# A change to a kernel

A Trainium2 kernel in raw Bass. Each change is traced through the code before it is run; then its result is given, and at the end why.

## The inputs

The reference program's inputs, by name, type and shape:

~~~text
x: float32 [2048, 256]
adj: float32 [2048, 2048]
L0_gnn_weight: float32 [256, 256]
L2_gnn_Wq: float32 [256, 256]
L2_gnn_bq: float32 [256]
L2_gnn_Wk: float32 [256, 256]
L2_gnn_bk: float32 [256]
L2_gnn_Wv: float32 [256, 256]
L2_gnn_bv: float32 [256]
L3_gnn_Wks: float32 [8, 256, 64]
L3_gnn_Wqs: float32 [8, 256, 64]
L3_gnn_Wvs: float32 [8, 256, 64]
L3_gnn_Wo: float32 [8, 64, 256]
~~~

## The kernel

This version passes the check below. Parts that the changes do not touch are left out, as marked.

~~~python
import concourse.bass as bass
from concourse import mybir
from contextlib import ExitStack
F32 = mybir.dt.float32
F32R = mybir.dt.float32r
I32 = mybir.dt.int32
ALU = mybir.AluOpType
ACT = mybir.ActivationFunctionType
AX = mybir.AxisListType
P = 128
N = 2048
D = 256
TILES = N // P
DC = D // P
BLK = 512
CHUNKS = N // BLK
SUB = BLK // P
HELD = 4
HEADS = 8
KD = 64
HK = HEADS * KD
LN_EPS = 1e-5
EDGE_EPS = 1e-12
ATT_SCALE = float(D) ** -0.5
HEAD_SCALE = float(KD) ** -0.5
IDENTITY_BIAS = 0.01
MASK_VAL = 1e16
LOWEST = -3.0e38
Z_LAG = 3
FLAG_STEPS = 10
NORMS_BOUND = (1e8 / (D * HEAD_SCALE)) ** 2
def active(t, lag, count=TILES):
    return not isinstance(t, int) or lag <= t < count + lag
def wait(eng, sem, value):
    if not isinstance(value, int) or value > 0:
        eng.wait_ge(sem, value)
def own_instruction(eng, held):
    eng.sem_inc(held, 1)
def over_tiles(eng, step, lag=0, count=TILES, peel=2, slots=2, tail=0):
    for t in range(peel):
        step(t, t % slots)
    with eng.Fori(peel // slots, (count - tail) // slots) as group:
        for s in range(slots):
            step(group * slots + s, s)
    for t in range(count - tail, count + lag):
        step(t, t % slots)
def loaded(t, s, slots=2):
    return (t - s) * (16 // slots) + 16
def tile_cols(t):
    return bass.ds(t * P, P)
def f32(ap):
    return ap.bitcast(F32)
def build(nc, x, xT, adj, adjT, adj_diag, w0, wqT, bq, wkT, bk, wvT, bv, hwk, hwq, hwv, hwvT, hwo, hwo_rows,
          ident_in, out):
    with ExitStack() as ctx:
        def sb(name, shape, dt=F32):
            return ctx.enter_context(nc.sbuf_tensor(name, shape, dt))
        def sem(name):
            return ctx.enter_context(nc.semaphore(name))
        X = sb("X", [P, TILES, D])
        XT = sb("XT", [P, DC, N])
        opA_hi = sb("opA_hi", [P, TILES, D], F32R)
        opA_lo = sb("opA_lo", [P, TILES, D], F32R)
        with nc.sbuf_tensor("opB_hi", [P, TILES, D], F32R) as opB_hi, \
                nc.sbuf_tensor("opB_lo", [P, TILES, D], F32R) as opB_lo, \
                nc.sbuf_tensor("edges", [P, CHUNKS, BLK], F32R) as edges:
            pass
        X2 = sb("X2", [P, TILES, D])
        incidences = sb("incidences", [P, 2, N])
        heads = sb("heads", [P, N])
        keyT_hi = sb("keyT_hi", [P, DC, N], F32R)
        keyT_lo = sb("keyT_lo", [P, DC, N], F32R)
        raw = sb("raw", [P, 2, N])
        part_hi = sb("part_hi", [P, CHUNKS, BLK], F32R)
        part_lo = sb("part_lo", [P, CHUNKS, BLK], F32R)
        w0_sb = sb("w0_sb", [P, DC, D])
        wqT_sb = sb("wqT_sb", [P, DC, D])
        wkT_sb = sb("wkT_sb", [P, DC, D])
        wvT_sb = sb("wvT_sb", [P, DC, D])
        bq_sb = sb("bq_sb", [P, DC])
        bk_sb = sb("bk_sb", [P, DC])
        bv_sb = sb("bv_sb", [P, D])
        stage = sb("stage", [P, 2, HK * D // P])
        wvo_sb = sb("wvo_sb", [P, DC, D])
        ident = sb("ident", [P, P])
        ident_r = sb("ident_r", [P, P], F32R)
        ones = sb("ones", [P, P])
        ones_r = sb("ones_r", [P, 1], F32R)
# ... lines 89 to 102 left out
        redge = sb("redge", [P, TILES])
# ... lines 104 to 115 left out
        xT_tile = sb("xT_tile", [P, 2, DC, P])
# ... lines 117 to 131 left out
        psum = ctx.enter_context(nc.psum_tensor("psum", [P, 8, BLK], F32))
# ... lines 133 to 142 left out
        held_columns = bank[0][:, 0:2]
        edges_flat = edges[:, :, :].rearrange("p q n -> p (q n)")
        xw_out = [bank[(v + 2) % 4][:, 0:D] for v in range(4)]
        wvo_out = [bank[3][:, c * D:(c + 1) * D] for c in range(DC)]
        totals = bank[2][0:1, 0:4]
        acc_weighted = [wide[:, s, 0:D] for s in range(2)]
        rc_out = [wide[:, 2 + s, 0:P] for s in range(2)]
        inc = [incidences[:, k, :] for k in range(2)]
        HALF = N // 2
        xT_out1 = bank[0][:, 0:D].rearrange("p (c q) -> p c q", c=DC)
        key_out = bank[1][:, 0:D].rearrange("p (c q) -> p c q", c=DC)
        value_out = bank[2][:, 0:D]
        q_out = bank[3][:, 0:D].rearrange("p (c q) -> p c q", c=DC)
        xT_out2 = bank[3][:, D:2 * D].rearrange("p (c q) -> p c q", c=DC)
        attended = bank[2][:, 0:D]
        mixed = bank[2][:, D:2 * D]
        mixed_last = wide[:, 0, 0:D]
        def mixed_of(u):
            return mixed_last if isinstance(u, int) and u >= TILES - 3 else mixed
        ident_in_sem, x_in = sem("ident_in"), [sem(f"x_in{k}") for k in range(2)]
        xT_in, w_in, stage_vo_in, stage_qk_in = (sem(n) for n in ("xT_in", "w_in", "stage_vo_in", "stage_qk_in"))
        row_in = [sem(f"row_in{s}") for s in range(4)]
        row_summed, row_counted = sem("row_summed"), sem("row_counted")
        held_lo_done, held_summed, held_row, held_column, held_taken = (
            sem(n) for n in ("held_lo", "held_summed", "held_row", "held_column", "held_taken"))
        dve_held, pe_held = sem("dve_held"), sem("pe_held")
        consts, ones_ready, ident_ready = sem("consts"), sem("ones_ready"), sem("ident_ready")
        xw_done, wvo_ps, wvo_ready = sem("xw_done"), sem("wvo_ps"), sem("wvo_ready")
        norms_done, degree_step, flag_step = sem("norms_done"), sem("degree_step"), sem("flag_step")
        deg1_done, dinv_done, rcount_done = sem("deg1_done"), sem("dinv_done"), sem("rcount_done")
        z_hi, z_lo, totals_done = sem("z_hi"), sem("z_lo"), sem("totals_done")
        def named(prefix, names):
            return {n: sem(f"{prefix}_{n}") for n in names.split()}
        L0 = named("l0", "in0 in1 hi lo chunk_used acc branch y stats mv veps rstd xn")
        L1 = named("l1", "in0 in1 rc_diag rc_ps heads inc acc y stats mv veps rstd xn rows "
                         "signs xT_ps xT xT_all key_ps key_hi key_lo value_ps value value_hi value_lo")
        L2 = named("l2", "in0 in1 q_ps qf q_hi q_lo scores masked mx nmax exp tr_ps w_hi w_lo attended "
                         "rsum y stats mv veps rstd xn rows xT_ps xT xT_all mixed "
                         "y3 stats3 mv3 veps3 rstd3 out stored0 stored1")
        G = named("l3", "weights key_ps key_hi key_lo value_ps value_hi value_lo adj_in q_ps qf q_hi q_lo "
                        "scores penalty taken masked mx exp tr_ps w_hi w_lo attended rsum head head_t_ps head_t mixed "
                        "added stats mv veps rstd normed stored0 stored1 zeroed")
        head_wq, head_wk, head_wv = (stage[:, 0, k * DC * KD:(k + 1) * DC * KD].rearrange("p (c k) -> p c k", c=DC)
                                     for k in range(3))
        head_wo = stage[0:KD, 1, 0:D]
        head_key_hi, head_key_lo = keyT_hi[0:KD, 0, :], keyT_lo[0:KD, 0, :]
        head_value_hi, head_value_lo = opA_hi[:, :, 0:KD], opA_lo[:, :, 0:KD]
        head_qf, head_q_hi, head_q_lo = qf[0:KD, 0, :], q_hi[0:KD, 0, :], q_lo[0:KD, 0, :]
        head_key_out = wide[0:KD, :, :]
        head_value_out = [bank[2 + k][:, :].rearrange("p (t k) -> p t k", t=TILES // 2) for k in range(2)]
        head_q_out = bank[3][0:KD, 0:P]
        head_attended = bank[2][:, 0:KD]
        head_padded = vf[:, 0:P]
        head_T_out, head_T = bank[3][:, 0:P], qf[:, 1, :]
        head_mixed = bank[2][:, 0:D]
        scores_sb, adj_sb = raw[:, 0, :], raw[:, 1, :]
        def needed(eng):
            eng.wait_ge(flag_step, FLAG_STEPS)
            return eng.value_load(flag_int[0:1, 0:1], min_val=0, max_val=2 * N * N + 1) >= 1
        def heads_and_tiles(eng, per_head, per_tile):
            with eng.Fori(0, HEADS) as h:
                per_head(h)
                with eng.Fori(0, TILES) as t:
                    per_tile(h * TILES + t, t)
        def operand_tiles(t, s):
            if not isinstance(t, int) or t > HELD + 2:
                return [(t - Z_LAG, (s - Z_LAG) % 4)]
            return [(v, v) for v in {HELD: (0,), HELD + 1: (1,), HELD + 2: (2, 3)}.get(t, ())]
        def next_split(t, s):
            if not isinstance(t, int) or HELD + 2 <= t < TILES:
                return [(t - HELD, s, q) for q in range(CHUNKS)]
            return [(0, 0, q) for q in range(CHUNKS)] if t == 0 else [None] * CHUNKS
        def late_split(t):
            return [(1, 1, q) for q in range(CHUNKS) if t == q + 1] if isinstance(t, int) else []
        def score_order(u):
            return (0, 2, 1, 3) if isinstance(u, int) and u == 0 else range(CHUNKS)
# ... lines 219 to 222 left out
        def _(sp):
            def rows(t, s):
                wait(sp, row_summed, t - 3)
                wait(sp, row_counted, t - 3)
                held = isinstance(t, int) and t < HELD
                sp.dma_start(row_slot[s], (adjT if held else adj)[tile_cols(t), :]).then_inc(row_in[s], 16)
            over_tiles(sp, rows, peel=4, slots=4)
            def blocks0(n, s):
                if isinstance(n, int) and n < 2:
                    sp.wait_ge(row_summed, TILES - 3 + n)
                    sp.wait_ge(row_counted, TILES - 3 + n)
                wait(sp, L0["lo"], (n - 1) * CHUNKS)
                sp.dma_start(raw[:, s, :], adjT[tile_cols(n + HELD), :]).then_inc(L0[f"in{s}"], 16)
                if isinstance(n, int) and n < 2:
                    sp.wait_ge(row_summed, TILES - 1 + n)
                    sp.wait_ge(row_counted, TILES - 1 + n)
                    half = slice(n * TILES // 2, (n + 1) * TILES // 2)
                    sp.dma_start(X[:, half, :], x[:, half, :]).then_inc(x_in[n], 16)
                if isinstance(n, int) and n == 1:
                    for dst, src in later_weights:
                        sp.dma_start(dst, src).then_inc(w_in, 16)
            over_tiles(sp, blocks0, count=TILES - HELD)
            def blocks1(t, s):
                if isinstance(t, int) and t < 2:
                    sp.wait_ge(L0["lo"], (TILES - HELD - 1 + t) * CHUNKS)
                wait(sp, L1["inc"], (t - 1) * 2)
                wait(sp, L1["signs"], t - 1)
                sp.dma_start(raw[:, s, :], adjT[tile_cols(t), :]).then_inc(L1[f"in{s}"], 16)
            over_tiles(sp, blocks1)
            def attention(t, s):
                if active(t, 4):
                    u = t - 4
                    sp.wait_ge(L2["out"], u + 1)
                    sp.dma_start(out[tile_cols(u), :], out_tile[:, s, :]).then_inc(L2[f"stored{s}"], 16)
                if active(t, 0):
                    if isinstance(t, int) and t < 2:
                        sp.wait_ge(L1["inc"], (TILES - 1 + t) * 2)
                        sp.wait_ge(L1["signs"], TILES - 1 + t)
                    wait(sp, L2["tr_ps"], (t - 1) * CHUNKS)
                    sp.dma_start(raw[:, s, :], adj[tile_cols(t), :]).then_inc(L2[f"in{s}"], 16)
            over_tiles(sp, attention, lag=4, peel=4)
            for s in range(2):
                sp.wait_ge(L2[f"stored{s}"], 16 * TILES // 2)
            with sp.If(needed(sp)):
                def weights(h):
                    sp.wait_ge(G["added"], h * TILES + 1)
                    for dst, src in ((head_wq, hwq), (head_wk, hwk), (head_wv, hwv)):
                        sp.dma_start(dst, src.rearrange("p (c h k) -> p c h k", c=DC, h=HEADS)[:, :, h, :])\
                            .then_inc(G["weights"], 16)
                    sp.dma_start(head_wo, hwo_rows[bass.ds(h * KD, KD), :]).then_inc(G["weights"], 16)
                def adjacency(n, t):
                    sp.wait_ge(G["taken"], n + 1)
                    sp.dma_start(adj_sb, adj[tile_cols(t), :]).then_inc(G["adj_in"], 16)
                heads_and_tiles(sp, weights, adjacency)
                with sp.Fori(0, TILES // 2) as pair:
                    for s in range(2):
                        sp.wait_ge(G["normed"], pair * 2 + s + 1)
                        sp.dma_start(out[tile_cols(pair * 2 + s), :], out_tile[:, s, :])\
                            .then_inc(G[f"stored{s}"], 16)
                for s in range(2):
                    sp.wait_ge(G[f"stored{s}"], 16 * TILES // 2 + 16)
        @block.gpsimd
        def _(pool):
            nc.gpsimd.memset(minus_half[:, :], -0.5).then_inc(consts, 1)
            nc.gpsimd.memset(ones[:, :], 1.0).then_inc(consts, 1)
            nc.gpsimd.memset(sums[:, :], 0.0).then_inc(consts, 1)
            nc.gpsimd.memset(ln_eps[:, :], LN_EPS).then_inc(consts, 1)
            nc.gpsimd.memset(below_one[:, :], -(1.0 - 2.0 ** -24)).then_inc(consts, 1)
            pool.wait_ge(consts, 5)
            def degree(t, s):
                one = bass.ds(t, 1)
                if isinstance(t, int) and t < HELD:
                    pool.wait_ge(held_taken, t + 1)
                else:
                    pool.wait_ge(row_summed, t + 1)
                nc.gpsimd.tensor_tensor(deg1[:, one], deg[:, one], ones[:, 0:1], ALU.add).then_inc(deg1_done, 1)
                pool.wait_ge(deg1_done, t + 1)
                nc.gpsimd.tensor_tensor(dinv[:, one], deg1[:, one], minus_half[:, 0:1], ALU.pow)\
                    .then_inc(dinv_done, 1)
            over_tiles(pool, degree, peel=HELD)
            pool.wait_ge(degree_step, 1)
            nc.gpsimd.tensor_tensor(rcount[:, :], count_safe[:, :], minus_half[:, :], ALU.pow)\
                .then_inc(rcount_done, 1)
            def norm_scale(L, t, s):
                pool.wait_ge(L["mv"], t + 1)
                nc.gpsimd.tensor_tensor(veps[:, s, :], mv[:, s, 1:2], ln_eps[:, :], ALU.add).then_inc(L["veps"], 1)
                pool.wait_ge(L["veps"], t + 1)
                nc.gpsimd.tensor_tensor(rstd[:, s, :], veps[:, s, :], minus_half[:, 0:1], ALU.pow)\
                    .then_inc(L["rstd"], 1)
            def keep_rows(L, t, s):
                pool.wait_ge(L["xn"], t + 1)
                nc.gpsimd.tensor_copy((X2 if L is L1 else X)[:, t, :], xn[:, s, :]).then_inc(L["rows"], 1)
            def step0(t, s):
                norm_scale(L0, t, s)
            over_tiles(pool, step0)
            def step1(t, s):
                norm_scale(L1, t, s)
                keep_rows(L1, t, s)
                pool.wait_ge(L1["xT"], t + 1)
                nc.gpsimd.tensor_copy(XT[:, :, tile_cols(t)], xT_tile[:, s, :, :]).then_inc(L1["xT_all"], 1)
            over_tiles(pool, step1)
            def step2(t, s):
                if active(t, 1):
                    u = t - 1
                    pool.wait_ge(L2["mv3"], u + 1)
                    nc.gpsimd.tensor_tensor(veps3[:, :], mv3[:, 1:2], ln_eps[:, :], ALU.add)\
                        .then_inc(L2["veps3"], 1)
                    pool.wait_ge(L2["veps3"], u + 1)
                    nc.gpsimd.tensor_tensor(rstd3[:, :], veps3[:, :], minus_half[:, 0:1], ALU.pow)\
                        .then_inc(L2["rstd3"], 1)
                if active(t, 0):
                    norm_scale(L2, t, s)
                    keep_rows(L2, t, s)
                if active(t, 1):
                    u = t - 1
                    pool.wait_ge(L2["xT"], u + 1)
                    nc.gpsimd.tensor_copy(XT[:, :, tile_cols(u)], xT_tile[:, 1 - s, :, :]).then_inc(L2["xT_all"], 1)
            over_tiles(pool, step2, lag=1)
            with pool.If(needed(pool)):
                with pool.Fori(0, TILES) as t:
                    pool.wait_ge(G["mv"], t + 1)
                    nc.gpsimd.tensor_tensor(veps3[:, :], mv3[:, 1:2], ln_eps[:, :], ALU.add).then_inc(G["veps"], 1)
                    pool.wait_ge(G["veps"], t + 1)
                    nc.gpsimd.tensor_tensor(rstd3[:, :], veps3[:, :], minus_half[:, 0:1], ALU.pow)\
                        .then_inc(G["rstd"], 1)
        @block.scalar
        def _(act):
# ... lines 350 to 356 left out
            def degree(t, s):
                if isinstance(t, int) and t < HELD:
                    act.wait_ge(row_in[s], loaded(t, s, 4))
                    nc.scalar.activation(held_hi[t], row_slot[s], ACT.Copy).then_inc(row_summed, 1)
                elif active(t, 0):
                    act.wait_ge(row_in[s], loaded(t, s, 4))
                    wait(act, row_summed, t)
                    nc.scalar.activation(sign_out[:, :], row_slot[s], ACT.Copy,
# ... lines 365 to 376 left out
            def head_diagonal(t, s):
                wait(act, L1["rc_ps"], t - 1)
                nc.scalar.activation(diag_rc[:, s, :], ident[:, :], ACT.Copy, scale=rcount[:, bass.ds(t, 1)])\
                    .then_inc(L1["rc_diag"], 1)
            over_tiles(act, degree, lag=Z_LAG, peel=8, slots=4)
            act.wait_ge(row_summed, TILES)
            def weight_norms():
                act.wait_ge(L1["signs"], 4)
                act.wait_ge(stage_qk_in, 32)
                for s in range(2):
                    wait(act, norms_done, s)
                    nc.scalar.activation(sign_out[:, 0:HK * DC], stage[:, s, :], ACT.Square,
                                         accum_out=sums[:, 1 + s:2 + s]).then_inc(norms_done, 1)
                act.wait_ge(norms_done, 2)
            def split_hi(L, t, s, q):
                if q == 0:
                    act.wait_ge(L[f"in{s}"], loaded(t, s))
                wait(act, L["chunk_used"], (t - 1) * CHUNKS + q + 1)
                nc.scalar.activation(part_hi[:, q, :], raw[:, s, q * BLK:(q + 1) * BLK], ACT.Copy)\
                    .then_inc(L["hi"], 1)
            def step0(t, s):
                if isinstance(t, int) and t == HELD:
                    act.wait_ge(rcount_done, 1)
                    for k in range(2):
                        head_diagonal(k, k)
                for chunk in next_split(t, s):
                    if chunk:
                        split_hi(L0, *chunk)
                if isinstance(t, int) and 1 <= t <= HELD:
                    u = t - 1
                    act.wait_ge(L0["acc"], u + 1)
                    wait(act, L0["y"], u)
                    nc.scalar.activation(branch[:, :], held_acc[u], ACT.Relu, scale=dinv[:, u:u + 1])\
                        .then_inc(L0["branch"], 1)
                for chunk in late_split(t):
                    split_hi(L0, *chunk)
                if isinstance(t, int) and t == 1:
                    act.wait_ge(wvo_ready, DC)
                    for k, src in ((0, hwq), (1, hwk)):
                        act.dma_start(stage[:, k, :], src).then_inc(stage_qk_in, 16)
            over_tiles(act, step0, lag=2, peel=HELD + 2)
            act.wait_ge(w_in, 16 * len(later_weights))
            def queries_hi(t):
                act.wait_ge(L2["qf"], DC * (t + 1))
                wait(act, L2["scores"], t * CHUNKS)
                nc.scalar.activation(q_hi[:, :, :], qf[:, :, :], ACT.Copy).then_inc(L2["q_hi"], 1)
            def step1(t, s):
                for q in range(CHUNKS):
                    if q == 1 and isinstance(t, int) and t == TILES + 1:
                        queries_hi(0)
                    if q == 0 and active(t, 3):
                        w = t - 3
                        act.wait_ge(L1["xT_ps"], w + 1)
                        wait(act, L1["value_ps"], w - 1)
                        wait(act, L1["xT_all"], w - 1)
                        nc.scalar.activation(xT_tile[:, 1 - s, :, :], xT_out1, ACT.Copy).then_inc(L1["xT"], 1)
                    if q == 1 and active(t, 0):
                        act.wait_ge(L1[f"in{s}"], loaded(t, s))
                        wait(act, L1["signs"], t)
                        nc.scalar.activation(sign_out[:, :], raw[:, s, :], ACT.Sign, bias=below_one[:, :],
                                             accum_out=signs[:, bass.ds(t, 1)]).then_inc(L1["signs"], 1)
                    if q == 1 and active(t, 0, TILES - 2):
                        head_diagonal(t + 2, s)
                    if q == 2 and active(t, 3):
                        w = t - 3
                        act.wait_ge(L1["key_ps"], w + 1)
                        for c in range(DC):
                            nc.scalar.activation(keyT_hi[:, c, tile_cols(w)], key_out[:, c, :], ACT.Identity,
                                                 bias=bk_sb[:, c:c + 1]).then_inc(L1["key_hi"], 1)
                        act.wait_ge(L1["value"], w + 1)
                        nc.scalar.activation(opA_hi[:, w, :], vf[:, :], ACT.Copy).then_inc(L1["value_hi"], 1)
                if isinstance(t, int) and t == 3:
                    weight_norms()
            over_tiles(act, step1, lag=3, peel=4, tail=2)
            def weights_hi(u, q):
                act.wait_ge(L2["tr_ps"], u * CHUNKS + q + 1)
                wait(act, L2["attended"], (u - 1) * CHUNKS + q + 1)
                nc.scalar.activation(part_hi[:, q, :], bank[q % 2][:, :], ACT.Copy).then_inc(L2["w_hi"], 1)
            def step2(t, s):
                if active(t, 2):
                    weights_hi(t - 2, 0)
                    weights_hi(t - 2, 1)
                if isinstance(t, int) and t == 1:
                    queries_hi(1)
                if active(t, 1):
                    u = t - 1
                    act.wait_ge(L2["nmax"], u + 1)
                    wait(act, L2["rsum"], u - 1)
                    nc.scalar.activation(raw[:, 1 - s, :], raw[:, 1 - s, :], ACT.Exp, bias=nmax[:, 1 - s, :],
                                         accum_out=wsum[:, 1 - s, :]).then_inc(L2["exp"], 1)
                if active(t, 0) and not (isinstance(t, int) and t < 2):
                    queries_hi(t)
                if active(t, 2):
                    weights_hi(t - 2, 2)
                if active(t, 3):
                    u = t - 3
                    act.wait_ge(L2["xT_ps"], u + 1)
                    wait(act, L2["mixed"], u - 1)
                    wait(act, L2["xT_all"], u - 1)
                    act.wait_ge(L2["qf"], DC * (t + 1) if active(t, 0) else DC * TILES)
                    nc.scalar.activation(xT_tile[:, 1 - s, :, :], xT_out2, ACT.Copy).then_inc(L2["xT"], 1)
                if active(t, 2):
                    weights_hi(t - 2, 3)
            over_tiles(act, step2, lag=3, peel=4)
            with act.If(needed(act)):
                def head_operands(h):
                    act.wait_ge(G["key_ps"], h + 1)
                    nc.scalar.activation(head_key_hi, head_key_out, ACT.Copy).then_inc(G["key_hi"], 1)
                    act.wait_ge(G["value_ps"], h + 1)
                    for k in range(2):
                        nc.scalar.activation(head_value_hi[:, k * TILES // 2:(k + 1) * TILES // 2, :],
                                             head_value_out[k], ACT.Copy).then_inc(G["value_hi"], 1)
# ... lines 489 to 501 left out
        def _(dve):
            def held_to_row(r):
                dve.wait_ge(held_summed, r + 1)
                nc.vector.tensor_reduce(out=held_rows, in_=held_rows_out.rearrange("p w (k i) -> p w i k", i=P),
                                        axis=AX.X, op=ALU.add).then_inc(held_row, 1)
            def held_to_columns(r):
                dve.wait_ge(held_column, r + 1)
                nc.vector.tensor_copy(deg_count[:, :, r], held_columns).then_inc(held_taken, 1)
            def degree(t, s):
# ... lines 511 to 517 left out
                elif active(t, 0):
                    dve.wait_ge(row_in[s], loaded(t, s, 4))
                    wait(dve, row_counted, t)
                    nc.vector.tensor_scalar(part_lo[:, :, :].rearrange("p q n -> p (q n)"), row_slot[s], 0.0, 0.0,
# ... lines 522 to 534 left out
            nc.vector.tensor_scalar(count_safe[:, :], count[:, :], EDGE_EPS ** 2, None, ALU.max)\
                .then_inc(degree_step, 1)
            def split_lo(L, t, s, q):
                dve.wait_ge(L["hi"], t * CHUNKS + q + 1)
                nc.vector.tensor_tensor(part_lo[:, q, :], raw[:, s, q * BLK:(q + 1) * BLK], f32(part_hi[:, q, :]),
                                        ALU.subtract).then_inc(L["lo"], 1)
            def statistics(L, u, b):
                dve.wait_ge(L["y"], u + 1)
                nc.vector.bn_stats(stats[:, b, :], ysum[:, b, :]).then_inc(L["stats"], 1)
                dve.wait_ge(L["stats"], u + 1)
                wait(dve, L["rstd"], u - 1)
                own_instruction(dve, dve_held)
                nc.vector.bn_aggr(mv[:, b, :], stats[:, b, :]).then_inc(L["mv"], 1)
            def norm(L, u, b):
                dve.wait_ge(L["rstd"], u + 1)
                if L is not L0:
                    wait(dve, L["rows"], u - 1)
                normed = X[:, u, :] if L is L0 else xn[:, b, :]
                nc.vector.tensor_scalar(normed, ysum[:, b, :], mv[:, b, 0:1], rstd[:, b, :],
                                        ALU.subtract, ALU.mult).then_inc(L["xn"], 1)
            def incidence(t, s, k):
                cols = slice(k * HALF, (k + 1) * HALF)
                part = raw[:, s, cols]
                if k == 0:
                    dve.wait_ge(L1[f"in{s}"], loaded(t, s))
                    dve.wait_ge(L1["rc_ps"], t + 1)
                nc.vector.scalar_tensor_tensor(
                    heads[:, cols].rearrange("p (j i) -> p j i", i=P), part.rearrange("p (j i) -> p j i", i=P), 0.0,
                    rc_out[s].rearrange("p (o i) -> p o i", o=1).broadcast_to([P, HALF // P, P]),
                    ALU.is_gt, ALU.mult).then_inc(L1["heads"], 1)
                dve.wait_ge(L1["heads"], t * 2 + k + 1)
                nc.vector.tensor_tensor(inc[s][:, cols], part, heads[:, cols], ALU.add).then_inc(L1["inc"], 1)
            def step0(t, s):
                for q, chunk in enumerate(next_split(t, s)):
                    if chunk:
                        split_lo(L0, *chunk)
                    if q == 1 and active(t, 2):
                        norm(L0, t - 2, s)
                if isinstance(t, int) and t == TILES:
                    incidence(0, 0, 0)
                if active(t, 1):
                    b, u = 1 - s, t - 1
                    if not (isinstance(u, int) and u < HELD):
                        dve.wait_ge(L0["acc"], u + 1)
                        wait(dve, L0["y"], u)
                        nc.vector.tensor_scalar(branch[:, :], acc_weighted[b], dinv[:, bass.ds(u, 1)], 0.0,
                                                ALU.mult, ALU.max).then_inc(L0["branch"], 1)
                    if isinstance(t, int) and t == 1:
                        dve.wait_ge(x_in[0], 16)
                    if isinstance(t, int) and t == HELD + 1:
                        dve.wait_ge(x_in[1], 16)
                    dve.wait_ge(L0["branch"], u + 1)
                    nc.vector.tensor_tensor(ysum[:, b, :], branch[:, :], X[:, u, :], ALU.add).then_inc(L0["y"], 1)
                    statistics(L0, u, b)
                for chunk in late_split(t):
                    split_lo(L0, *chunk)
                if isinstance(t, int) and t == TILES:
                    incidence(0, 0, 1)
            over_tiles(dve, step0, lag=2, peel=HELD + 2)
            dve.wait_ge(rcount_done, 1)
            nc.vector.tensor_tensor(head_sum[:, :], count[:, :], rcount[:, :], ALU.mult).then_inc(degree_step, 1)
            dve.wait_ge(degree_step, 2)
            nc.vector.tensor_tensor(edge_deg[:, :], head_sum[:, :], deg[:, :], ALU.add).then_inc(degree_step, 1)
            dve.wait_ge(degree_step, 3)
            nc.vector.reciprocal(redge[:, :], edge_deg[:, :]).then_inc(degree_step, 1)
            dve.wait_ge(w_in, 16 * len(later_weights))
            def full_edges():
                dve.wait_ge(L1["signs"], TILES)
                nc.vector.tensor_scalar(diag_sign[:, :], diag[:, :], 1.0 - 2.0 ** -24, None, ALU.is_gt)\
                    .then_inc(flag_step, 1)
                nc.vector.tensor_scalar(diag_least[:, :], diag[:, :], 1.0 - 2.0 ** -24, None, ALU.is_ge)\
                    .then_inc(flag_step, 1)
                dve.wait_ge(flag_step, 2)
                nc.vector.tensor_tensor(diag_sign[:, :], diag_sign[:, :], diag_least[:, :], ALU.add)\
                    .then_inc(flag_step, 1)
                dve.wait_ge(flag_step, 3)
                nc.vector.tensor_tensor(signs[:, :], signs[:, :], diag_sign[:, :], ALU.subtract).then_inc(flag_step, 1)
                dve.wait_ge(flag_step, 4)
                nc.vector.tensor_scalar(signs[:, :], signs[:, :], float(N), None, ALU.add).then_inc(flag_step, 1)
                dve.wait_ge(flag_step, 5)
                nc.vector.reduce_sum(sums[:, 0:1], signs[:, :], axis=AX.X).then_inc(flag_step, 1)
            def mask_scores(u, b, n, q):
                dve.wait_ge(L2["scores"], u * CHUNKS + n + 1)
                own_instruction(dve, dve_held)
                part = raw[:, b, q * BLK:(q + 1) * BLK]
                nc.vector.tensor_tensor_reduce(out=part, in0=wide[:, q, :], in1=part, scale=2.0,
                                               scalar=LOWEST, op0=ALU.add, op1=ALU.max,
                                               accum_out=mx[:, q:q + 1]).then_inc(L2["masked"], 1)
            def queries(t):
                dve.wait_ge(L2["q_ps"], t + 1)
                wait(dve, L2["q_hi"], t)
                wait(dve, L2["q_lo"], t)
                for c in range(DC):
                    nc.vector.tensor_scalar(qf[:, c, :], q_out[:, c, :], bq_sb[:, c:c + 1], ATT_SCALE / 2,
                                            ALU.add, ALU.mult).then_inc(L2["qf"], 1)
            def queries_lo(t):
                dve.wait_ge(L2["q_hi"], t + 1)
                nc.vector.tensor_tensor(q_lo[:, :, :], qf[:, :, :], f32(q_hi[:, :, :]), ALU.subtract)\
                    .then_inc(L2["q_lo"], 1)
            def step1(t, s):
                if isinstance(t, int) and t == TILES + 1:
                    queries(0)
                for q in range(CHUNKS):
                    if q % 2 == 1 and active(t, 0) and not (isinstance(t, int) and t == 0):
                        incidence(t, s, q // 2)
                    if q == 1 and isinstance(t, int) and t == TILES + 1:
                        queries_lo(0)
                        full_edges()
                    if q == 1 and isinstance(t, int) and t == TILES + 2:
                        dve.wait_ge(L2["in0"], 16)
                        for n, chunk in enumerate(score_order(0)[:3]):
                            mask_scores(0, 0, n, chunk)
                        queries(1)
                    if q == 0 and active(t, 2):
                        wait(dve, L1["xT_ps"], t - 3)
                        norm(L1, t - 2, s)
                    if q == 2 and active(t, 3):
                        w = t - 3
                        dve.wait_ge(L1["value_ps"], w + 1)
                        wait(dve, L1["value_hi"], w)
                        wait(dve, L1["value_lo"], w)
                        nc.vector.tensor_tensor(vf[:, :], value_out, bv_sb[:, :], ALU.add).then_inc(L1["value"], 1)
                        dve.wait_ge(L1["key_hi"], DC * w + DC)
                        for c in range(DC):
                            nc.vector.scalar_tensor_tensor(keyT_lo[:, c, tile_cols(w)], key_out[:, c, :],
                                                           bk_sb[:, c:c + 1], f32(keyT_hi[:, c, tile_cols(w)]),
                                                           ALU.add, ALU.subtract).then_inc(L1["key_lo"], 1)
                        dve.wait_ge(L1["value_hi"], w + 1)
                        nc.vector.tensor_tensor(opA_lo[:, w, :], vf[:, :], f32(opA_hi[:, w, :]), ALU.subtract)\
                            .then_inc(L1["value_lo"], 1)
                if active(t, 1):
                    b, u = 1 - s, t - 1
                    dve.wait_ge(L1["acc"], u + 1)
                    nc.vector.scalar_tensor_tensor(ysum[:, b, :], acc_weighted[b], redge[:, bass.ds(u, 1)],
                                                   X[:, u, :], ALU.mult, ALU.add).then_inc(L1["y"], 1)
                    statistics(L1, u, b)
            over_tiles(dve, step1, lag=3, peel=4)
# ... lines 672 to 683 left out
            def weights_lo(u, q):
                dve.wait_ge(L2["w_hi"], u * CHUNKS + q + 1)
                nc.vector.tensor_tensor(part_lo[:, q, :], bank[q % 2][:, :], f32(part_hi[:, q, :]),
                                        ALU.subtract).then_inc(L2["w_lo"], 1)
            def step2(t, s):
                if isinstance(t, int) and t == 2:
                    needs_general_path()
                def layer3_sum(u):
                    dve.wait_ge(L2["mixed"], u + 1)
                    nc.vector.tensor_tensor(y3[:, :], mixed_of(u), xn[:, s, :], ALU.add).then_inc(L2["y3"], 1)
                    dve.wait_ge(L2["y3"], u + 1)
                    nc.vector.bn_stats(stats3[:, :], y3[:, :]).then_inc(L2["stats3"], 1)
                    dve.wait_ge(L2["stats3"], u + 1)
                    own_instruction(dve, dve_held)
                    nc.vector.bn_aggr(mv3[:, :], stats3[:, :]).then_inc(L2["mv3"], 1)
                def layer2_sum(u, b):
                    dve.wait_ge(L2["attended"], (u + 1) * CHUNKS)
                    dve.wait_ge(L2["exp"], u + 1)
                    nc.vector.reciprocal(rsum[:, :], wsum[:, b, :]).then_inc(L2["rsum"], 1)
                    dve.wait_ge(L2["rsum"], u + 1)
                    nc.vector.scalar_tensor_tensor(ysum[:, b, :], attended, rsum[:, :], X2[:, u, :],
                                                   ALU.mult, ALU.add).then_inc(L2["y"], 1)
                last_weights = isinstance(t, int) and t == TILES + 1
                if active(t, 4) and not last_weights:
# ... lines 708 to 723 left out
                if active(t, 1):
                    b, u = 1 - s, t - 1
                    dve.wait_ge(L2[f"in{b}"], loaded(u, b))
                    wait(dve, L2["mx"], u)
                    for n, q in enumerate(score_order(u)):
# ... lines 729 to 752 left out
            with dve.If(needed(dve)):
                dve.wait_ge(L2["out"], TILES)
                dve.wait_ge(L2["xT_all"], TILES)
                dve.wait_ge(L2["stored0"], 16 * TILES // 2)
                dve.wait_ge(L2["stored1"], 16 * TILES // 2)
# ... lines 758 to 760 left out
                dve.wait_ge(G["taken"], 1)
                nc.vector.memset(mx[:, :], 0.0).then_inc(G["added"], 1)
                def head_operands(h):
                    dve.wait_ge(G["key_hi"], h + 1)
# ... lines 765 to 772 left out
                def tile(n, t):
# ... lines 774 to 780 left out
                    dve.wait_ge(G["penalty"], 2 * n + 1)
                    nc.vector.tensor_scalar(adj_sb, adj_sb, -1.0, 1.0, ALU.mult, ALU.add).then_inc(G["penalty"], 1)
                    dve.wait_ge(G["scores"], n + 1)
                    dve.wait_ge(G["penalty"], 2 * n + 2)
                    nc.vector.scalar_tensor_tensor(scores_sb, adj_sb, -MASK_VAL,
                                                   wide[:, :, :].rearrange("p q n -> p (q n)"),
                                                   ALU.mult, ALU.add).then_inc(G["taken"], 1)
                    dve.wait_ge(G["taken"], n + 2)
                    on_diagonal = scores_sb[:, tile_cols(t)]
                    nc.vector.scalar_tensor_tensor(on_diagonal, ident[:, :], IDENTITY_BIAS, on_diagonal,
                                                   ALU.mult, ALU.add).then_inc(G["masked"], 1)
                    dve.wait_ge(G["masked"], n + 1)
                    nc.vector.reduce_max(nmax[:, 1, :], scores_sb, axis=AX.X).then_inc(G["mx"], 1)
# ... lines 794 to 805 left out
                    dve.wait_ge(G["mixed"], n + 1)
                    nc.vector.tensor_tensor(X[:, t, :], X[:, t, :], head_mixed, ALU.add).then_inc(G["added"], 1)
                heads_and_tiles(dve, head_operands, tile)
                dve.wait_ge(G["added"], HEADS * TILES + 1)
                for s in range(2):
                    dve.sem_inc(G[f"stored{s}"], 16)
# ... lines 812 to 823 left out
        def _(pe):
# ... lines 825 to 837 left out
            def held_turn(r):
                pe.wait_ge(held_row, r + 1)
                for w in range(2):
                    last = nc.tensor.matmul(held_columns[:, w:w + 1], held_rows[:, w, :], ones[0:1, 0:1],
                                            start=True, stop=True)
                last.then_inc(held_column, 1)
# ... lines 844 to 883 left out
                    last = nc.tensor.matmul(held_acc[r], lo, opA_hi[:, v, :], start=False, stop=v == TILES - 1)
                    if v == TILES - 1:
                        last.then_inc(L0["acc"], 1)
            def weighted_sum(t, s, q):
                pe.wait_ge(L0["lo"], t * CHUNKS + q + 1)
                for k in range(SUB):
                    j = q * SUB + k
                    hi, lo = (part[:, q, k * P:(k + 1) * P] for part in (part_hi, part_lo))
                    nc.tensor.matmul(acc_weighted[s], hi, opA_hi[:, j, :], start=j == 0, stop=False)
                    nc.tensor.matmul(acc_weighted[s], hi, opA_lo[:, j, :], start=False, stop=False)
                    last = nc.tensor.matmul(acc_weighted[s], lo, opA_hi[:, j, :], start=False, stop=False)
                last.then_inc(L0["chunk_used"], 1)
            def head_columns(t, s):
                pe.wait_ge(L1["rc_diag"], t + 1)
                wait(pe, L1["heads"], (t - 1) * 2)
                nc.tensor.matmul(rc_out[s], ones[:, :], diag_rc[:, s, :], start=True, stop=True)\
                    .then_inc(L1["rc_ps"], 1)
            def incidence_sum(t, s, q):
                if q % 2 == 0:
                    pe.wait_ge(L1["inc"], t * 2 + q // 2 + 1)
                for k in range(SUB):
                    j = q * SUB + k
                    last = nc.tensor.matmul(acc_weighted[s], inc[s][:, j * P:(j + 1) * P], X[:, j, :],
                                            start=j == 0, stop=j == TILES - 1)
                if q == CHUNKS - 1:
                    last.then_inc(L1["acc"], 1)
            def step0(t, s):
                if isinstance(t, int) and t < HELD:
                    return
                pe.wait_ge(L0["branch"], t - HELD + 1 if isinstance(t, int) and t < HELD + 2 else t - 1)
                for q in range(CHUNKS):
                    weighted_sum(t - HELD, s, q)
                nc.tensor.matmul(acc_weighted[s], ident_r[:, :], opA_hi[:, t, :], start=False, stop=False)
                nc.tensor.matmul(acc_weighted[s], ident_r[:, :], opA_lo[:, t, :], start=False, stop=True)\
                    .then_inc(L0["acc"], 1)
                if isinstance(t, int) and t == HELD + 1:
                    for k in range(2):
                        head_columns(k, k)
            over_tiles(pe, step0, peel=HELD + 2)
            pe.wait_ge(w_in, 16 * len(later_weights))
            def queries(t):
                wait(pe, L2["qf"], DC * t)
                if active(t, 4):
                    pe.wait_ge(L2["xT"], t - 3)
                for o in range(DC):
                    for c in range(DC):
                        last = nc.tensor.matmul(q_out[:, o, :], wqT_sb[:, c, o * P:(o + 1) * P],
                                                XT[:, c, tile_cols(t)], start=c == 0, stop=c == DC - 1)
                last.then_inc(L2["q_ps"], 1)
            def scores(u, q):
                for c in range(DC):
                    keys = slice(q * BLK, (q + 1) * BLK)
                    nc.tensor.matmul(wide[:, q, :], q_hi[:, c, :], keyT_hi[:, c, keys], start=c == 0, stop=False)
                    nc.tensor.matmul(wide[:, q, :], q_hi[:, c, :], keyT_lo[:, c, keys], start=False, stop=False)
                    last = nc.tensor.matmul(wide[:, q, :], q_lo[:, c, :], keyT_hi[:, c, keys],
                                            start=False, stop=c == DC - 1)
                last.then_inc(L2["scores"], 1)
            def step1(t, s):
                if isinstance(t, int) and t == TILES + 1:
                    pe.wait_ge(L2["q_lo"], 1)
                    pe.wait_ge(L1["y"], TILES - 1)
                    pe.wait_ge(L1["key_lo"], DC * (TILES - 4))
                    scores(0, 0)
                    scores(0, 2)
                for q in range(CHUNKS):
                    if q == 1 and isinstance(t, int) and t == TILES:
                        pe.wait_ge(L1["xT_all"], 1)
                        queries(0)
                    if q == 1 and isinstance(t, int) and t == TILES + 1:
                        pe.wait_ge(L1["y"], TILES)
                        scores(0, 1)
                        pe.wait_ge(L1["xT_all"], 2)
                        queries(1)
                    if active(t, 0):
                        if q == 0:
                            if isinstance(t, int) and t < 2:
                                pe.wait_ge(L0["branch"], TILES - 1 + t)
                            wait(pe, L1["y"], t - 1)
                        if isinstance(t, int) and t == 0:
                            pe.wait_ge(L0["xn"], (q + 1) * SUB)
                        incidence_sum(t, s, q)
                        if q == CHUNKS - 1 and active(t, 0, TILES - 2):
                            head_columns(t + 2, s)
                    if q == 0 and active(t, 2):
                        v = t - 2
                        pe.wait_ge(L1["xn"], v + 1)
                        wait(pe, L1["xT"], v)
                        for c in range(DC):
                            last = nc.tensor.transpose(xT_out1[:, c, :], xn[:, s, c * P:(c + 1) * P], ident[:, :])
                        last.then_inc(L1["xT_ps"], 1)
                    if q == 2 and active(t, 2):
                        v = t - 2
                        pe.wait_ge(L1["xT"], v + 1)
                        wait(pe, L1["key_lo"], DC * v)
                        wait(pe, L1["value"], v)
                        for o in range(DC):
                            for c in range(DC):
                                last = nc.tensor.matmul(key_out[:, o, :], wkT_sb[:, c, o * P:(o + 1) * P],
                                                        xT_tile[:, s, c, :], start=c == 0, stop=c == DC - 1)
                        last.then_inc(L1["key_ps"], 1)
                        for c in range(DC):
                            last = nc.tensor.matmul(value_out, xT_tile[:, s, c, :], wvT_sb[:, c, :],
                                                    start=c == 0, stop=c == DC - 1)
                        last.then_inc(L1["value_ps"], 1)
# ... lines 988 to 990 left out
            pe.wait_ge(L1["value_lo"], TILES)
            pe.wait_ge(L1["xT_all"], TILES)
            def step2(t, s):
                if isinstance(t, int) and t == 2:
# ... lines 995 to 1006 left out
                def transpose_weights(q):
                    if q == 0:
                        pe.wait_ge(L2["exp"], v + 1)
                    wait(pe, L2["w_lo"], v * CHUNKS + q - 1)
                    for k in range(SUB):
                        j = q * SUB + k
                        last = nc.tensor.transpose(bank[q % 2][:, k * P:(k + 1) * P],
                                                   raw[:, s, j * P:(j + 1) * P], ident[:, :])
                    last.then_inc(L2["tr_ps"], 1)
# ... lines 1016 to 1032 left out
                def transpose_rows(u):
                    pe.wait_ge(L2["xn"], u + 1)
                    wait(pe, L2["xT"], u)
                    pe.wait_ge(L2["qf"], DC * t if active(t, 0) else DC * TILES)
                    for c in range(DC):
                        last = nc.tensor.transpose(xT_out2[:, c, :], xn[:, 1 - s, c * P:(c + 1) * P], ident[:, :])
                    last.then_inc(L2["xT_ps"], 1)
                def mix(u):
                    pe.wait_ge(L2["xT"], u + 1)
                    wait(pe, L2["y3"], u)
                    if mixed_of(u) is mixed:
# ... lines 1044 to 1072 left out
            with pe.If(needed(pe)):
                def head_operands(h):
                    pe.wait_ge(G["added"], h * TILES + 1)
                    pe.wait_ge(G["weights"], h * 64 + 64)
                    for q in range(CHUNKS):
# ... lines 1078 to 1089 left out
                def tile(n, t):
                    pe.wait_ge(G["added"], n + 1)
                    for c in range(DC):
                        last = nc.tensor.matmul(head_q_out, head_wq[:, c, :], XT[:, c, tile_cols(t)],
# ... lines 1094 to 1127 left out
def kernel(x, adj, L0_gnn_weight, L2_gnn_Wq, L2_gnn_bq, L2_gnn_Wk, L2_gnn_bk, L2_gnn_Wv, L2_gnn_bv,
# ... lines 1129 to 1133 left out
    def chunked(w):
        w = np.asarray(w)
        return w.reshape(-1, P, w.shape[1]).transpose(1, 0, 2)
    def heads_side_by_side(w):
        return np.asarray(w).transpose(1, 0, 2).reshape(D, HK)
    arrays = dict(
        x=x.reshape(TILES, P, D).transpose(1, 0, 2),
        xT=chunked(x.T),
# ... lines 1142 to 1158 left out
    args = {name: nc.dram_tensor(f"{name}_dram", a.shape, mybir.dt.from_np(a.dtype), kind="ExternalInput").ap()
            for name, a in arrays.items()}
    out = nc.dram_tensor("out_dram", (N, D), F32, kind="ExternalOutput").ap()
# ... lines 1162 to 1165 left out
~~~

## The check

Each version is built for the chip and then run in the instruction-level simulator with its race detector on. The run must end, and the outputs must be finite and agree with the reference within bounds. A version can fail by a data race, a semaphore race, a deadlock, NaN or inf, wrong values, a read of memory that it has not written, or a refusal by the build. The simulator fills memory that was never written with NaN and refuses most reads of bytes that still belong to an earlier tile. The race detector takes semaphore waits and drains, with what follows from them, as order. Queue order serves between TensorE's matmuls and transposes, except in the row-tile case below; on another engine it does not order a compute instruction's write after an earlier compute instruction's read, whatever the distance. It also counts as data races, when nothing orders them, two engines on one PSUM bank and 32-partition quadrant, reads included; two matmuls from different row tiles of one tiling mode into one bank and quadrant; and two Pool instructions in which different Q7 cores both read or both write the same 16 partitions, the cores being counted from each operand's start partition. A wait on an engine's compute instruction covers its earlier compute instructions. Most reads of SBUF or PSUM bytes last written under another tensor's name are refused, padding included.

## Change 1, to the kernel above

~~~diff
--- before.py
+++ after.py
@@ -62,12 +62,11 @@
         opA_hi = sb("opA_hi", [P, TILES, D], F32R)
         opA_lo = sb("opA_lo", [P, TILES, D], F32R)
         with nc.sbuf_tensor("opB_hi", [P, TILES, D], F32R) as opB_hi, \
-                nc.sbuf_tensor("opB_lo", [P, TILES, D], F32R) as opB_lo, \
-                nc.sbuf_tensor("edges", [P, CHUNKS, BLK], F32R) as edges:
+                nc.sbuf_tensor("opB_lo", [P, TILES, D], F32R) as opB_lo:
             pass
         X2 = sb("X2", [P, TILES, D])
         incidences = sb("incidences", [P, 2, N])
-        heads = sb("heads", [P, N])
+        edges = sb("edges", [P, CHUNKS, BLK], F32R)
         keyT_hi = sb("keyT_hi", [P, DC, N], F32R)
         keyT_lo = sb("keyT_lo", [P, DC, N], F32R)
         raw = sb("raw", [P, 2, N])
@@ -165,7 +164,7 @@
         row_summed, row_counted = sem("row_summed"), sem("row_counted")
         held_lo_done, held_summed, held_row, held_column, held_taken = (
             sem(n) for n in ("held_lo", "held_summed", "held_row", "held_column", "held_taken"))
-        dve_held, pe_held = sem("dve_held"), sem("pe_held")
+        dve_held, pe_held, pool_held, sp_held = (sem(f"{n}_held") for n in ("dve", "pe", "pool", "sp"))
         consts, ones_ready, ident_ready = sem("consts"), sem("ones_ready"), sem("ident_ready")
         xw_done, wvo_ps, wvo_ready = sem("xw_done"), sem("wvo_ps"), sem("wvo_ready")
         norms_done, degree_step, flag_step = sem("norms_done"), sem("degree_step"), sem("flag_step")
@@ -179,6 +178,7 @@
         L2 = named("l2", "in0 in1 q_ps qf q_hi q_lo scores masked mx nmax exp tr_ps w_hi w_lo attended "
                          "rsum y stats mv veps rstd xn rows xT_ps xT xT_all mixed "
                          "y3 stats3 mv3 veps3 rstd3 out stored0 stored1")
+        added = [sem(f"l1_added{s}") for s in range(2)]
         G = named("l3", "weights key_ps key_hi key_lo value_ps value_hi value_lo adj_in q_ps qf q_hi q_lo "
                         "scores penalty taken masked mx exp tr_ps w_hi w_lo attended rsum head head_t_ps head_t mixed "
                         "added stats mv veps rstd normed stored0 stored1 zeroed")
@@ -245,7 +245,9 @@
             def blocks1(t, s):
                 if isinstance(t, int) and t < 2:
                     sp.wait_ge(L0["lo"], (TILES - HELD - 1 + t) * CHUNKS)
-                wait(sp, L1["inc"], (t - 1) * 2)
+                if active(t, 2):
+                    sp.wait_ge(added[s], loaded(t - 2, s) * 2)
+                    own_instruction(sp, sp_held)
                 wait(sp, L1["signs"], t - 1)
                 sp.dma_start(raw[:, s, :], adjT[tile_cols(t), :]).then_inc(L1[f"in{s}"], 16)
             over_tiles(sp, blocks1)
@@ -256,7 +258,7 @@
                     sp.dma_start(out[tile_cols(u), :], out_tile[:, s, :]).then_inc(L2[f"stored{s}"], 16)
                 if active(t, 0):
                     if isinstance(t, int) and t < 2:
-                        sp.wait_ge(L1["inc"], (TILES - 1 + t) * 2)
+                        sp.wait_ge(added[t], loaded(TILES - 2 + t, t) * 2)
                         sp.wait_ge(L1["signs"], TILES - 1 + t)
                     wait(sp, L2["tr_ps"], (t - 1) * CHUNKS)
                     sp.dma_start(raw[:, s, :], adj[tile_cols(t), :]).then_inc(L2[f"in{s}"], 16)
@@ -312,15 +314,29 @@
             def keep_rows(L, t, s):
                 pool.wait_ge(L["xn"], t + 1)
                 nc.gpsimd.tensor_copy((X2 if L is L1 else X)[:, t, :], xn[:, s, :]).then_inc(L["rows"], 1)
+            def add_weights(t, s):
+                for k in range(2):
+                    cols = slice(k * HALF, (k + 1) * HALF)
+                    pool.wait_ge(L1["heads"], t * 2 + k + 1)
+                    own_instruction(pool, pool_held)
+                    pool.dma_start(inc[s][:, cols], raw[:, s, cols], accum_op=ALU.add).then_inc(added[s], 16)
             def step0(t, s):
+                if isinstance(t, int) and t == TILES - 1:
+                    add_weights(0, 0)
                 norm_scale(L0, t, s)
-            over_tiles(pool, step0)
+            over_tiles(pool, step0, tail=2)
             def step1(t, s):
-                norm_scale(L1, t, s)
-                keep_rows(L1, t, s)
-                pool.wait_ge(L1["xT"], t + 1)
-                nc.gpsimd.tensor_copy(XT[:, :, tile_cols(t)], xT_tile[:, s, :, :]).then_inc(L1["xT_all"], 1)
-            over_tiles(pool, step1)
+                if active(t, 2):
+                    keep_rows(L1, t - 2, s)
+                if active(t, 3):
+                    u = t - 3
+                    pool.wait_ge(L1["xT"], u + 1)
+                    nc.gpsimd.tensor_copy(XT[:, :, tile_cols(u)], xT_tile[:, 1 - s, :, :]).then_inc(L1["xT_all"], 1)
+                if active(t, 0) and not (isinstance(t, int) and t == 0):
+                    add_weights(t, s)
+                if active(t, 1):
+                    norm_scale(L1, t - 1, 1 - s)
+            over_tiles(pool, step1, lag=3, peel=4)
             def step2(t, s):
                 if active(t, 1):
                     u = t - 1
@@ -559,11 +575,9 @@
                     dve.wait_ge(L1[f"in{s}"], loaded(t, s))
                     dve.wait_ge(L1["rc_ps"], t + 1)
                 nc.vector.scalar_tensor_tensor(
-                    heads[:, cols].rearrange("p (j i) -> p j i", i=P), part.rearrange("p (j i) -> p j i", i=P), 0.0,
+                    inc[s][:, cols].rearrange("p (j i) -> p j i", i=P), part.rearrange("p (j i) -> p j i", i=P), 0.0,
                     rc_out[s].rearrange("p (o i) -> p o i", o=1).broadcast_to([P, HALF // P, P]),
                     ALU.is_gt, ALU.mult).then_inc(L1["heads"], 1)
-                dve.wait_ge(L1["heads"], t * 2 + k + 1)
-                nc.vector.tensor_tensor(inc[s][:, cols], part, heads[:, cols], ALU.add).then_inc(L1["inc"], 1)
             def step0(t, s):
                 for q, chunk in enumerate(next_split(t, s)):
                     if chunk:
@@ -597,6 +611,7 @@
             nc.vector.tensor_tensor(edge_deg[:, :], head_sum[:, :], deg[:, :], ALU.add).then_inc(degree_step, 1)
             dve.wait_ge(degree_step, 3)
             nc.vector.reciprocal(redge[:, :], edge_deg[:, :]).then_inc(degree_step, 1)
+            dve.wait_ge(degree_step, 4)
             dve.wait_ge(w_in, 16 * len(later_weights))
             def full_edges():
                 dve.wait_ge(L1["signs"], TILES)
@@ -899,8 +914,8 @@
                 nc.tensor.matmul(rc_out[s], ones[:, :], diag_rc[:, s, :], start=True, stop=True)\
                     .then_inc(L1["rc_ps"], 1)
             def incidence_sum(t, s, q):
-                if q % 2 == 0:
-                    pe.wait_ge(L1["inc"], t * 2 + q // 2 + 1)
+                if q == 0:
+                    pe.wait_ge(added[s], loaded(t, s) * 2)
                 for k in range(SUB):
                     j = q * SUB + k
                     last = nc.tensor.matmul(acc_weighted[s], inc[s][:, j * P:(j + 1) * P], X[:, j, :],
~~~

### Trace

1. Hunks in order.
 - `edges` leaves the discarded allocation and becomes a kept tensor where `heads` stood; `heads` goes.
 - Semaphores `pool_held`, `sp_held` and `added[0..1]` appear.
 - SP `blocks1` and `attention` replace waits on `L1["inc"]` by waits on `added`.
 - Pool gains `add_weights`, an accumulating DMA `raw[:, s, cols]` into `inc[s][:, cols]`. Its `step0` gets `tail=2`, and its `step1` is reordered with `lag=3, peel=4`.
 - DVE `incidence` writes `inc[s]` directly, and its own wait on `heads` and its add go. DVE gains `wait_ge(degree_step, 4)`.
 - PE `incidence_sum` waits once, at q == 0, on `added[s]`.

2. Layout. Before, opB_hi (16 KiB), opB_lo (16 KiB) and edges (8 KiB) were freed, and X2, incidences and heads (16, 16, 8) took the same bytes. Now `edges` is a kept 8 KiB tensor at the third place. The total is unchanged, and later addresses do not move. The alias of `heads` over `edges` is gone. `inc[0]` and `inc[1]` still lie on opB_lo, and every byte of `inc` is written by DVE under the name `incidences` before the DMA reads it.

3. Legality of the DMA. The Trainium skill's DMA page says that accumulation belongs to SWDGE, issued from GpSimd; the line is `pool.dma_start(..., accum_op=ALU.add)`. Both sides are F32 SBUF, 128 partitions, 1024 elements per row. The source and destination are distinct, and the halves k=0 and k=1 are disjoint. The value is mask*rc + raw, the same sum as before.

4. Does the accumulate overlap another access to its bytes? The page warns that nothing holds the bytes between its read and its write. The DVE write comes before it: `pool.wait_ge(L1["heads"], t * 2 + k + 1)`. The raw load is before that, since DVE waited on `in{s}`. PE reads after `added[s]`. That leaves the next DVE write of the slot.

5. Slot reuse of `inc[s]`. DVE `incidence(t)` waits for `rc_ps` t+1. `head_columns(t)` is issued by PE in step t-2, after `incidence_sum(t-2, s, 3)`, and TensorE matmuls complete in program order. That sum waited for the full `added[s]` of tile t-2. So `rc_ps` covers both the PE reads and the DMAs. For t=0 and 1 the columns come at PE `step0` t=5, after the held sums, which covers opB_lo. Closed by `dve.wait_ge(L1["rc_ps"], t + 1)`.

6. Counts. `loaded(t, s) * 2` gives 32 at t=s, 64 at t=s+2 and 256 at t=14 or 15. Each tile adds 2 x 16, and 8 tiles per slot make 256. Could tile t+2's increments meet the wait for tile t? They need `heads` of t+2, hence `rc_ps` t+3, which PE gives after its wait for tile t. On SP, tile t's DMA needs the load that follows the wait for t-2. Every wait therefore asks for everything issued so far, so the skill's warning about two DMAs on one semaphore does not bite.

7. Reuse of `raw`. Readers are DVE, the DMA and ACT's Sign. `blocks1(t)` waits for `added[s]` of t-2, which follows the DVE read, and for `signs` t-1. At t=2 that is 32 and 1. `attention(0)` waits for added[0] = 256 and signs 15; `attention(1)` for added[1] = 256 and signs 16. All readers are covered.

8. Does Pool's new order lock in L0? With `tail=2` the loop runs Fori(1, 7), tiles 2..13, then 14 and 15. At 15, `add_weights(0, 0)` comes before `norm_scale(L0, 15)` and wants heads 2. DVE at t=16 needs rstd 15 for norm(14), already given by Pool tile 14. Statistics(15) needs only rstd 14, then `incidence(0, 0, 1)` runs. Pool goes on, and DVE t=17 gets rstd 16. PE's last chunk of tile 0 wants `L0["xn"]` 16, reached likewise. No cycle.

9. L1, middle trip t=6. Pool: keep_rows(4) needs xn 5, from DVE step 6 at q=0; XT copy(3) needs xT 4, from ACT step 6; add_weights(6) needs heads 13 and 14; norm_scale(5) needs mv 6, from the end of DVE step 6.
 DVE step 6 needs rstd 5 (Pool step 5), rows 3, in0 of tile 6 (added of tile 4, signs 5), rc_ps 7 (PE step 4), and value_ps 4 (PE step 5, needing added of tile 5). Then acc 6 needs added of tile 5. Each need lies earlier, so there is no cycle.

10. L1 ends. t=0: Pool does nothing, as tile 0 was added already. t=1: add_weights(1), norm_scale(0). t=16: keep_rows(14), copy(13), norm_scale(15). t=17: keep_rows(15), copy(14). t=18: copy(15). Slots `1 - s` match odd lags. PE's final wait for xT_all 16 also covers keep_rows(15), so X2 is complete for layer 2.

11. The removed DVE wait on `heads` also ordered DVE against itself. What leaned on it?
 - `redge`: now closed by `dve.wait_ge(degree_step, 4)`.
 - ysum[b] rewritten for u after norm(u-2) read it: `acc` u+1 follows added of u, which follows heads 2u+2, issued after norm(u-2) in DVE step u. Ordered.
 - stats[b]: wait `y` u+1 covers bn_aggr(u-2).
 - mv[b]: wait `stats` u+1 covers norm(u-2).
 - vf: `value_lo` w and `value_hi` w+1 cover both directions.
 - X from L0's norm read in L1's sum: PE waited for xn 16 before acc 1.
 - xn[b]: rows and xT_ps waits stay.

12. Pool against itself: veps[s] is rewritten after mv u+1, and DVE's bn_aggr waited for rstd u-1, the pow of tile u-2. At the L0 boundary, DVE's norms 14 and 15 waited for rstd 15 and 16. rstd[s] is rewritten after DVE's norm(u-2), covered by mv. Ordered.

13. PSUM. `head_columns(t+2)` still waits for heads (t+1)*2, so rc_out[s] has been read. `scores(0, 2)` enters the bank of rc_out[0] at t=17; PE has already waited for added[0] = 256, which includes DVE's read of tile 14. No collision.

14. Weighing. No fault was found. The riskiest new access is the DMA's read-modify-write of `inc[s]`, closed before it by the `heads` wait and after it by `added[s]` together with `rc_ps`. What remains is builder behaviour for the accumulating DMA and the omitted lines. The forecast is a pass.

Verdict before the run: it passes the check (chance of passing: 85 in 100).

### Result

The version passed the check. It also gave the right result on a Trainium2 chip.

## Why change 1 passed

A near version failed with a data race:

~~~text
RaceCondition: Single-core race (core 0)
READ(redge) without proper synchronization with prior op WRITE(redge) which is DVE instruction #174, but this READ is only synchronized with DVE instructions through #173.
Prior Instruction I-1790 : DVE Reciprocal wait:S[degree_step]>=3 out=[dt.float32@redge_set:[[16, 128], [1, 16]]] in=[dt.float32@edge_deg_set:[[16, 128], [1, 16]]]  update:S[degree_step]++1
[cut]
~~~

From that version to this one (the hunks that bear on the fault; 6 others are left out):

~~~diff
--- before.py
+++ after.py
@@ -613,4 +612,5 @@
             dve.wait_ge(degree_step, 3)
             nc.vector.reciprocal(redge[:, :], edge_deg[:, :]).then_inc(degree_step, 1)
+            dve.wait_ge(degree_step, 4)
             dve.wait_ge(w_in, 16 * len(later_weights))
             def full_edges():
~~~

The change removes `dve.wait_ge(L1["heads"], t * 2 + k + 1)` from `incidence`. In the passing kernel that wait also protected `redge`. The first read of `redge` is the layer-1 sum at t = 1, u = 0. Before it, `incidence(1, 1, 0)` and `incidence(1, 1, 1)` made DVE wait for `heads` 3 and 4. Those are DVE increments issued after the reciprocal, and by the check's rule a wait on an engine's compute instruction covers its earlier compute instructions.

Without them, the sum waits for `L1["acc"]` 1. That reaches back through tile 0's accumulating DMAs to `heads` 2, and through PE's wait for `L0["xn"]` 16 to the last layer-0 norm. DVE issued both in `step0`, before the reciprocal. This version closes the gap with `dve.wait_ge(degree_step, 4)`, met only by the reciprocal's own increment.

The near version lacks that line. Its message names `redge`, the reciprocal as DVE instruction #174, and a read ordered only through #173. The reciprocal's own wait was `degree_step` 3. The six other hunks between the two versions are not printed; the printed one supplies exactly the order that the message finds missing.

The second risk, the read-modify-write of `inc[s]`, is closed by `heads` before it, by full `added[s]` counts before PE reads, and by `rc_ps` before DVE rewrites the slot.

The trace in hindsight. The forecast was right. Step 11 decided it: it asked what leaned on the removed `heads` wait, named `redge` first and closed it with `dve.wait_ge(degree_step, 4)`. It did not show that `acc` 1 fails to cover the reciprocal; the near version's message does. Recounted, the numbers of step 6 hold: 32 at t = s, 64 at t = s + 2, 256 at t = 14 and 15. Step 5's "after the held sums" rested partly on left-out lines of PE, and step 14 left the builder's handling of the accumulating DMA open. The run settles that this build and check accept both, and the chip run gave the right result.

To carry over. When a same-engine wait is removed together with the instruction that it guarded, list the later reads and rewrites on that engine that it also ordered, including reads of values made before the loop, and find for each a remaining wait that reaches past the earlier access, or add a wait or an explicit drain.
